# A change to a kernel

A Trainium2 kernel in raw Bass. Each change is traced through the code before it is run; then its result is given, and at the end why.

## The inputs

The reference program's inputs, by name, type and shape:

~~~text
L0_attn_x: float32 [4, 512, 256]
L0_attn_W_K: float32 [16, 128, 256]
L0_attn_W_Q: float32 [16, 128, 256]
L0_attn_W_V: float32 [16, 128, 256]
L0_attn_W_O: float32 [256, 2048]
L0_ffn_down_w: float32 [256, 128]
L0_ffn_down_b: float32 [128]
L0_ffn_up_w: float32 [128, 256]
L0_ffn_up_b: float32 [256]
L0_ffn_router_w: float32 [256, 8]
L0_ffn_router_b: float32 [8]
L0_ffn_shared_w1: float32 [128, 128]
L0_ffn_shared_b1: float32 [128]
L0_ffn_shared_w2: float32 [128, 128]
L0_ffn_shared_b2: float32 [128]
L0_ffn_core_w: float32 [256, 256]
L0_ffn_core_b: float32 [256]
L0_ffn_e0_w1: float32 [128, 128]
L0_ffn_e0_b1: float32 [128]
L0_ffn_e0_w2: float32 [128, 128]
L0_ffn_e0_b2: float32 [128]
L0_ffn_e1_w1: float32 [128, 256]
L0_ffn_e1_b1: float32 [256]
L0_ffn_e1_w2: float32 [256, 128]
L0_ffn_e1_b2: float32 [128]
L0_ffn_e2_w1: float32 [128, 384]
L0_ffn_e2_b1: float32 [384]
L0_ffn_e2_w2: float32 [384, 128]
L0_ffn_e2_b2: float32 [128]
L0_ffn_e3_w1: float32 [128, 512]
L0_ffn_e3_b1: float32 [512]
L0_ffn_e3_w2: float32 [512, 128]
L0_ffn_e3_b2: float32 [128]
L0_ffn_e4_w1: float32 [128, 128]
L0_ffn_e4_b1: float32 [128]
L0_ffn_e4_w2: float32 [128, 128]
L0_ffn_e4_b2: float32 [128]
L0_ffn_e5_w1: float32 [128, 256]
L0_ffn_e5_b1: float32 [256]
L0_ffn_e5_w2: float32 [256, 128]
L0_ffn_e5_b2: float32 [128]
L0_ffn_e6_w1: float32 [128, 384]
L0_ffn_e6_b1: float32 [384]
L0_ffn_e6_w2: float32 [384, 128]
L0_ffn_e6_b2: float32 [128]
L0_ffn_e7_w1: float32 [128, 512]
L0_ffn_e7_b1: float32 [512]
L0_ffn_e7_w2: float32 [512, 128]
L0_ffn_e7_b2: float32 [128]
L0_c: float32 [4, 256]
L0_wmod: float32 [256, 1536]
~~~

## The kernel

This version passes the check below. Parts that the changes do not touch are left out, as marked.

~~~python
from contextlib import ExitStack
import concourse.bass as bass
from concourse import mybir
F32 = mybir.dt.float32
F32R = mybir.dt.float32r
U32 = mybir.dt.uint32
ALU = mybir.AluOpType
ACT = mybir.ActivationFunctionType
AX = mybir.AxisListType
B, S, D, H, DH = 4, 512, 256, 16, 128
NU = B * H
NG = 4
HID = [128, 256, 384, 512, 128, 256, 384, 512]
NC = sum(HID) // 128
ORDER = [3, 2, 0, 1, 4, 5, 6, 7]
PLACE = [n for n, e in enumerate(ORDER) for _ in range(HID[e] // 128)]
LAG = 3
FIRST_ACC = 6
EULER = 2.718281828459045
WARM = 60, 16, 12
INV = 1.0 / float(DH) ** 0.5
BIG = 3.0e38
F_W1, F_DOWN, F_CORE, F_SH1, F_SH2, F_UP, F_RT = 0, 2560, 2816, 3328, 3456, 3584, 3840
F_END = 3856
W2_END = NC * 128
C_ID, C_MASK, C_EXM, C_IOTA, C_COST, C_RB, C_ONE, C_END = 0, 128, 640, 800, 808, 816, 824, 832
B_DOWN, B_SH1, B_B1, B_SH2, B_END = 0, 1, 2, 22, 23
P_OFF = [0, 128, 384, 768]
S_AT = [(1, 0), (2, 256), (1, 128), (0, 0)]
S_ORDER = [(1, [0, 2]), (0, [3]), (2, [1])]
T_BLK = [(0, 4), (4, 3), (8, 2), (7, 1)]
def unit(u):
    return u // 16, (u % 16) // 4, u % 4
def attention_plan():
    pre, post = {}, {}
    fill = {}
    def put(where, i, *events):
        where.setdefault(i, []).extend(events)
# ... lines 39 to 68 left out
        for ev in events:
            if ev[0] == "wh":
                loads.setdefault(i + 1, []).append(ev[1] + 2)
    for i in range(NU - 3):
        steps = list(fill.get(i, []))
        def add(*events):
            for ev in events:
                plan.append(ev)
                if steps and ev[0] in ("S", "q", "wo", "z", "v"):
                    plan.extend(steps.pop(0))
# ... lines 79 to 93 left out
    at = {}
    def put(t, j, *events):
        at.setdefault((t, j), []).extend(events)
# ... lines 97 to 122 left out
        def at_(i, *events):
            put(*divmod(i, NC + 1), *events)
# ... lines 125 to 160 left out
def EXP_OF(n):
    t, j = divmod(n, NC + 1)
    return t, (0 if j == 0 else 1 + PLACE[j - 1])
MISC = {"h": True, "q": True, "k": True, "v": True, "z": True, "wo": False, "h2": True, "r": False,
        "dn": True, "up": False, "wt": False, "D": False, "mg": False, "ms": False, "dt": False}
BY_V = (0, 1, 21, 22)
ACT_NM = ((0, 1), (1, 0), (1, 1))
OWN = [("acc", B - 1, 8)]
def build(nc, x, ct, wmod, wat, wfa, wfb, cst, bcol, b2, ub, cb, out, scr, scw):
    attention = attention_plan()
    plan = attention + ffn_plan()
    use, rd, last_of, bank_no, used_before = {}, {}, {}, {}, {}
    for n, ev in enumerate(plan):
        if ev[0] in MISC:
# ... lines 175 to 188 left out
    with ExitStack() as ctx:
        def sb(name, cols, dt=F32, parts=128):
            return ctx.enter_context(nc.sbuf_tensor(name, [parts, cols], dt))
        def sem(name):
            return ctx.enter_context(nc.semaphore(name))
        hh, hl = sb("hh", 4096, F32R), sb("hl", 4096, F32R)
        W = [sb("W0", 8192, F32R), sb("W1", 8192, F32R)]
        X = sb("X", 4096)
        tmp = sb("tmp", 1024)
        fb = sb("fb", 1024)
        stage = sb("stage", 2048)
        cc = sb("cc", C_END)
        gab = sb("gab", 1024 + 1280)
        bc = sb("bc", B_END)
        rows = sb("rows", 128 + 1024, parts=8)
        oub = sb("oub", 256)
        modt = sb("modt", 32)
        sil = sb("sil", 24)
        mv = sb("mv", 8 + 24)
        rs = sb("rs", 16)
        sm = sb("sm", 4)
        nb = sb("nb", 4)
        ri = sb("ri", 4)
        wg = sb("wg", 128)
        rt = sb("rt", 256)
        ebase = sb("ebase", 32)
        ru = sb("ru", 32, U32)
        g0 = sb("g0", 20 + 160 + 8)
        Dz = sb("Dz", 128, mybir.dt.bfloat16)
        Dm = sb("Dm", 128, parts=8)
        g0z = sb("g0z", 320, F32R)
        with ExitStack() as att:
            def sa(name, cols, dt=F32):
                return att.enter_context(nc.sbuf_tensor(name, [128, cols], dt))
            qk = sa("qk", 2048, F32R)
            PB = sa("PB", 1280)
            pt0 = sa("pth0", 1280, F32R), sa("ptl0", 1280, F32R)
            vh, vl = sa("vh", 2048, F32R), sa("vl", 2048, F32R)
            pt1 = sa("pth1", 1280, F32R), sa("ptl1", 1280, F32R)
            pth, ptl = [pt0[0], pt1[0]], [pt0[1], pt1[1]]
            zt = sa("zt", 2048, F32R)
        ur = sb("ur", 2048, F32R)
        Gr = sb("Gr", 4096, F32R)
        gob = sb("gob", 256)
        ol, oh = sb("ol", 512, F32R), sb("oh", 512, F32R)
        sb("gap", 512)
        prod = sb("prod", 1024)
        gxh, gxl = sb("gxh", 2048, F32R), sb("gxl", 2048, F32R)
        PS = [ctx.enter_context(nc.psum_tensor(f"S{n}", [128, 512], F32)) for n in range(3)]
        PT = [ctx.enter_context(nc.psum_tensor(f"T{n}", [128, 512], F32)) for n in range(2)]
        M = [ctx.enter_context(nc.psum_tensor(f"M{n}", [128, 512], F32)) for n in range(3)]
        ident = cc[:, C_ID:C_ID + 128]
        Yt = gab[:, 1024:2304]
        mask = cc[:, C_MASK:C_MASK + 512]
        s_x = [sem(f"s_x{b}") for b in range(B)]
        s_xh, s_nb = sem("s_xh"), sem("s_nb")
        s_ct, s_wm, s_wm2, s_c, s_b, s_bc, s_g, s_gb = (sem(n) for n in ("s_ct", "s_wm", "s_wm2", "s_c", "s_b", "s_bc", "s_g", "s_gb"))
        s_st = [sem("s_st0"), sem("s_st1")]
        s_wh, s_wl, s_wd, s_w1 = sem("s_wh"), sem("s_wl"), sem("s_wd"), sem("s_w1")
        s_sil, s_mod, s_mc, s_gr, s_gd = (sem(n) for n in ("s_sil", "s_mod", "s_mc", "s_gr", "s_gd"))
        mf, mh, me = sem("mf"), sem("mh"), sem("me")
# ... lines 250 to 252 left out
        s_v, s_a, s_mh = sem("s_v"), sem("s_a"), sem("s_mh")
# ... lines 254 to 257 left out
        s_g0, s_gz, s_dt, s_dc = (sem(n) for n in ("s_g0", "s_gz", "s_dt", "s_dc"))
# ... lines 259 to 264 left out
        s_ws = [sem(f"s_ws{t}") for t in range(B)]
        s_wb = [sem(f"s_wb{n}") for n in range(4)]
        s_fin, s_out = sem("s_fin"), sem("s_out")
        def bank(ev):
            return (M + PT)[bank_no[ev]]
        def hi_done(eng, n):
            eng.wait_ge(s_w1, 1) if n == 1 else eng.wait_ge(s_wh, n + (n == 0))
        def lo_done(eng, n):
            if n in BY_V:
                eng.wait_ge(s_wd, 1 + BY_V.index(n))
            else:
                eng.wait_ge(s_wl, n - 1)
        def hT(b, k):
            s = slice(b * 1024 + k * 512, b * 1024 + k * 512 + 512)
            return hh[:, s], hl[:, s]
        def hTc(b, k, c):
            s = slice(b * 1024 + k * 512 + c * 128, b * 1024 + k * 512 + c * 128 + 128)
            return hh[:, s], hl[:, s]
        def wt(slot, at, n):
            return W[slot][:, at:at + n], W[slot][:, 4096 + at:4096 + at + n]
        def z_half(u, c2):
            e = u % 2
            return 2 * e + c2 if u // 2 % 2 == 0 else e + 2 * c2
        def zs(u):
            if u == NU - 2:
                both = ur[:, 1024:2048].rearrange("p (s a n) -> p s a n", s=2, a=2)
                return both[:, :, 0], both[:, :, 1]
            n, m = z_half(u, 0), z_half(u, 1)
            both = zt[:].rearrange("p (s a n) -> p s a n", s=4, a=2)[:, n:m + 1:m - n]
            return both[:, :, 0], both[:, :, 1]
        def zc(u, c2, c):
            if u == NU - 2:
                o = 1024 + c2 * 512 + 128 * c
                return ur[:, o:o + 128], ur[:, o + 256:o + 384]
            o = z_half(u, c2) * 512 + 128 * c
            return zt[:, o:o + 128], zt[:, o + 256:o + 384]
        def P_blocks(i, j0, n):
            a = P_OFF[i] + 128 * j0
            return PB[:, a:a + 128 * n].rearrange("p (j s c) -> p j c s", s=32, c=4)
        def Y_blocks(k, n):
            return Yt.rearrange("p (c k r) -> p k c r", c=4, k=10)[:, k:k + 3 * n - 2:3]
        def pt_block(t, j):
            k, n = T_BLK[j]
            return t[:].rearrange("p (b k r) -> p k b r", b=4, k=10)[:, k:k + n]
        def u_at(t):
            o = (t % 2) * 1024
            return ur[:, o:o + 512], ur[:, o + 512:o + 1024]
        def gx_at(t, k):
            o = (t % 2) * 1024 + k * 512
            return gxh[:, o:o + 512], gxl[:, o:o + 512]
        def acc_at(t):
            return stage[:, 1024 + (t % 2) * 512:1536 + (t % 2) * 512]
        def Gs(n):
            o = (n + 2) % 4 * 1024
            return Gr[:, o:o + 512], Gr[:, o + 512:o + 1024]
        def wb_at(i):
            o = (i % 4 > 1) * 512
            return (gab if i % 4 in (0, 3) else tmp)[:, o:o + 512]
        def wT(t):
            return rows[0:8, 128 + (t % 2) * 512:640 + (t % 2) * 512]
        def xn_at(ev):
            return stage[:, 0:1024] if ev[:2] in (("h2", 2), ("h2", 3)) else tmp[:]
        def lane(pair, a, n):
            return pair[0][:, a:a + n], pair[1][:, a:a + n]
        def piece(n):
            if n < 16:
                return wat[n // 4][:, (n % 4) * 1024:(n % 4) * 1024 + 1024], (n // 4) % 2, (n % 4) * 1024, 1024
            if n < 20:
                a = (n - 16) * 1024
                w = min(1024, F_END - a)
                return wfa[:, a:a + w], 0, a, w
            a = (n - 20) * 1024
            w = min(1024, W2_END - a)
            return wfb[:, a:a + w], 1, a, w
        def piece_after(n):
            if n < 8:
                return None
            if n < 20:
                return ("wo", 8 * (n // 4) - 9, 1)
            return (("q", NU - 1), ("k", NU - 1), ("v", NU // 2 - 1, 1))[n - 20]
# ... lines 345 to 347 left out
        def _(sp):
            def load(n):
                src, _, _, w = piece(n)
                sp.dma_start(stage[:, (n % 2) * 1024:(n % 2) * 1024 + w], src).then_inc(s_st[n % 2], 16)
            def load_x(b):
                sp.dma_start(X[:, b * 1024:b * 1024 + 1024], x[:, b * 1024:b * 1024 + 1024]).then_inc(s_x[b], 16)
            for n, done in enumerate((s_x[0], s_xh)):
                sp.dma_start(X[:, 512 * n:512 * n + 512], x[:, 512 * n:512 * n + 512]).then_inc(done, 16)
            sp.dma_start(cc[:, 0:128], cst[:, 0:128]).then_inc(s_id, 16)
            sp.dma_start(PB[:, 0:1024], wmod[:, 0:1024]).then_inc(s_wm, 16)
            load(0)
            load(1)
            sp.dma_start(cc[:, 128:], cst[:, 128:]).then_inc(s_c, 16)
            load_x(1)
            sp.dma_start(X[:, 2048:4096], wmod[:, 1024:3072]).then_inc(s_wm2, 16)
            for ev in plan:
                if ev[0] == "ms":
                    sp.wait_ge(mf, use[ev] + 1)
                    load_x(2)
                    load_x(3)
                elif ev[0] == "ld":
                    n = ev[1]
                    lo_done(sp, n - 2)
                    load(n)
                elif ev[0] == "wt":
                    t = ev[1]
                    sp.wait_ge(me, use[ev] + 1)
                    sp.dma_start(scw[8 * t:8 * t + 8, :], wT(t)).then_inc(s_ws[t], 16)
                elif ev[0] == "wl":
                    i = ev[1]
                    sp.wait_ge(s_ws[i // 8], 16)
                    if i in (0, 3):
                        sp.wait_ge(me, use[("wo", NU // 2 - 5 + 4 * (i == 3), 1)] + 1)
                    elif i < 3:
                        sp.wait_ge(mf, use[("h2", 1, 1)] + 1)
                    else:
                        sp.wait_ge(s_ac, acc_no[divmod(i - 4, 8)[0], (i - 4) % 8 + 1] + 1)
                    row = i // 8 * 8 + ORDER[i % 8]
                    sp.dma_start(wb_at(i), scw[row:row + 1, :].broadcast_to([128, 512])).then_inc(s_wb[i % 4], 16)
                elif ev[0] == "tr":
                    u = ev[1]
                    sp.wait_ge(s_ty, u + 1)
                    if u >= 2:
                        sp.wait_ge(mf, use[("z", u - 2)] + 1)
                    for b in range(4):
                        src = Yt[32 * b:32 * b + 32, :].rearrange("p (c n) -> p c n", c=4)
                        sp.dma_start(ptl[u % 2][:, 320 * b:320 * b + 320].bitcast(F32), src).then_inc(s_pt[u % 2], 16)
                elif ev == ("z", NU - 1):
                    sp.wait_ge(s_gd, 32)
                    sp.wait_ge(s_pt[1], 64 * (NU // 2))
                    flat = scr[1].rearrange("(o b) n -> o (b n)", o=1)
                    sp.dma_start(gab[:, 1024:2048], flat.broadcast_to([128, 1024])).then_inc(s_gb, 16)
                elif ev[0] == "up" and (ev[2] == 1 or ev[1] == B - 1):
                    _, t, c = ev
                    sp.wait_ge(s_fin, 2 * t + c + 1)
                    s = slice(t * 1024 + 512 * c * (t == B - 1), t * 1024 + 512 * (c + 1))
                    sp.dma_start(out[:, s], X[:, s]).then_inc(s_out, 16)
            sp.wait_ge(s_out, 16 * (B + 1))
        @block.gpsimd
        def _(pool):
            pool.memset(rs[:, 12:16], -0.5).then_inc(s_mh, 1)
            pool.memset(ebase[:], float(EULER)).then_inc(s_mh, 1)
            pool.dma_start(bc[:], bcol).then_inc(s_bc, 16)
            pool.dma_start(rows[:, 0:128], b2).then_inc(s_b, 16)
            pool.dma_start(oub[:], ub.broadcast_to([128, 256])).then_inc(s_b, 16)
            pool.dma_start(gab[:, 0:256], cb.broadcast_to([128, 256])).then_inc(s_b, 16)
            ln_no = 0
            for ev in plan:
                if ev[0] == "st" and ev[2] == 3:
                    if ln_no == 0:
                        pool.wait_ge(s_mh, 2)
                    pool.wait_ge(s_ve, ln_no + 1)
                    pool.tensor_tensor(rs[:, 4:8], rs[:, 0:4], rs[:, 12:16], ALU.pow).then_inc(s_r0, 1)
                    ln_no += 1
                if ev[0] == "mg":
                    rg, g1, g2 = rows[0:4, 640:1152], gab[0:4, 0:512], gab[0:4, 512:1024]
                    pool.wait_ge(s_ob, 2)
                    pool.wait_ge(me, use[ev] + 1)
                    pool.tensor_scalar(g2, rg, 0.0, 0.5, ALU.is_ge, ALU.subtract).then_inc(s_gr, 1)
                    pool.wait_ge(s_gr, 1)
                    pool.tensor_tensor(g1, rg, g2, ALU.mult).then_inc(s_gr, 1)
                    pool.wait_ge(s_gr, 2)
                    pool.tensor_scalar(g1, g1, 0.125, 4.0, ALU.max, ALU.mult).then_inc(s_gr, 1)
                    pool.wait_ge(s_gr, 3)
                    pool.tensor_tensor(rg, g1, g2, ALU.mult).then_inc(s_gr, 1)
                    pool.wait_ge(s_gr, 4)
                    for n in range(2):
                        pool.dma_start(scr[n], rows[0:4, 640 + 256 * n:896 + 256 * n]).then_inc(s_gd, 16)
                if ev[0] == "mh":
                    pool.wait_ge(s_gd, 32)
                    flat = scr[0].rearrange("(o b) n -> o (b n)", o=1)
                    pool.dma_start(gab[:, 0:1024], flat.broadcast_to([128, 1024])).then_inc(s_g, 16)
                if ev[0] == "acc" and ev[2] > 0 and ev not in OWN:
                    _, t, e = ev
                    i = 8 * t + e - 1
                    pool.wait_ge(s_ac, acc_no[(t, e)] + 1)
                    pool.wait_ge(s_pa, i) if i else None
                    pool.tensor_tensor(acc_at(t), acc_at(t), prod[:, (i % 2) * 512:(i % 2) * 512 + 512],
                                       ALU.add).then_inc(s_pa, 1)
                if ev[0] == "rp" or (ev[0] == "rs" and ev[2] == 9):
                    pool.wait_ge(s_rt, 15 * ev[1] + (3 if ev[0] == "rp" else 10))
# ... lines 449 to 453 left out
                if ev == ("wh", 1):
                    _, slot, a, w = piece(1)
                    pool.wait_ge(s_st[1], 16)
                    pool.tensor_copy(wt(slot, a, w)[0], stage[:, 1024:2048]).then_inc(s_w1, 1)
                if ev[0] == "wh" and ev[1] not in BY_V:
                    n = ev[1]
# ... lines 460 to 462 left out
                    pool.tensor_tensor(lo, stage[:, (n % 2) * 1024:(n % 2) * 1024 + w], hi.bitcast(F32),
                                       ALU.subtract).then_inc(s_wl, 1)
                if ev[0] == "wo":
                    _, p, c2 = ev
# ... lines 467 to 470 left out
                    pool.tensor_tensor(X[:, a:a + 512], X[:, a:a + 512], fb[:, c2 * 512:c2 * 512 + 512],
                                       ALU.add).then_inc(s_y, 1)
                if ev[0] == "pt":
                    u = ev[1]
                    for c in range(1 if u == NU - 2 else 2):
                        s = slice(640 * c, 640 * c + 640)
                        pool.wait_ge(s_ph, 2 * u + c + 1)
                        pool.tensor_tensor(ptl[u % 2][:, s], ptl[u % 2][:, s].bitcast(F32),
                                           pth[u % 2][:, s].bitcast(F32), ALU.subtract).then_inc(s_pl, 1)
                if ev[0] == "hs":
                    _, t, k = ev
# ... lines 482 to 484 left out
                    pool.wait_ge(s_xg, 2 * t + k)
                    pool.tensor_tensor(stage[:, 0:512], a.bitcast(F32), l.bitcast(F32), ALU.add).then_inc(s_hs, 1)
                if ev[0] == "xb":
                    t = ev[1]
# ... lines 489 to 492 left out
                    pool.wait_ge(s_gb, 16)
                    pool.tensor_tensor(gob[:], oub[:], g, ALU.mult).then_inc(s_xb, 1)
                    pool.wait_ge(s_xb, 2 * t + 1)
                    y = X[:, t * 1024:t * 1024 + 1024].rearrange("p (a n) -> p a n", a=4)
                    gg = gob[:].rearrange("p (a n) -> p a n", a=1)
                    pool.tensor_tensor(y, y, gg.broadcast_to([128, 4, 256]), ALU.add).then_inc(s_xb, 1)
                if ev[0] == "up" and ev[1] < B - 1:
                    _, t, c = ev
                    y = X[:, t * 1024 + c * 512:t * 1024 + c * 512 + 512]
                    pool.wait_ge(s_xb, 2 * t + 2)
                    pool.wait_ge(me, use[ev] + 1)
                    pool.tensor_tensor(y, y, fb[:, c * 512:c * 512 + 512], ALU.add).then_inc(s_fin, 1)
        @block.scalar
        def _(act):
            act.dma_start(sil[:, 0:8], ct).then_inc(s_ct, 16)
            def exps(u, ns):
                for n in ns:
                    bk, chunks = S_ORDER[n]
                    act.wait_ge(s_M, 3 * u + n + 1)
                    if u > 0 and n == 0:
                        act.wait_ge(s_ty, u)
                    for i in chunks:
                        w = 128 * (i + 1)
                        a = S_AT[i][1]
                        ins = act.activation(PB[:, P_OFF[i]:P_OFF[i] + w], PS[bk][:, a:a + w], ACT.Exp,
                                             bias=nb[:, i:i + 1], scale=-1.0, accum_out=sm[:, i:i + 1])
                    ins.then_inc(s_E, 1)
            for ev in plan:
# ... lines 521 to 524 left out
                elif kind == "b1":
                    act.wait_ge(s_bc, 16)
                    act.activation(g0[:, 0:20], bc[:, B_B1:B_B1 + 20], ACT.Gelu).then_inc(s_g0, 1)
                elif kind == "wh" and ev[1] != 1:
                    n = ev[1]
                    _, slot, a, w = piece(n)
                    act.wait_ge(s_st[n % 2], 16 * (n // 2 + 1))
                    if piece_after(n):
                        act.wait_ge(mf, use[piece_after(n)] + 1)
                    act.copy(wt(slot, a, w)[0], stage[:, (n % 2) * 1024:(n % 2) * 1024 + w]).then_inc(s_wh, 1)
                elif kind == "nm" and ev[1:] in ACT_NM:
                    _, n, k = ev
# ... lines 537 to 545 left out
                elif kind in ("h", "h2"):
# ... lines 547 to 552 left out
                    scale = modt[:, o + 8 + 4 * k + b:o + 9 + 4 * k + b]
                    act.activation(hT(b, k)[0], bank(ev)[:], ACT.Identity, bias=bias, scale=scale).then_inc(mh, 1)
                    act.activation(bank(ev)[:], bank(ev)[:], ACT.Identity, bias=bias, scale=scale).then_inc(s_v, 1)
                elif kind == "norm":
                    u = ev[1]
# ... lines 558 to 602 left out
                elif kind == "w1":
# ... lines 604 to 606 left out
                    if n == 2:
                        act.wait_ge(s_ty, NU)
                    act.wait_ge(s_f1, n + 1)
                    act.activation(Gs(n)[0], PS[n % 3][:], ACT.Gelu, bias=bias).then_inc(s_gh, 1)
                    act.activation(PS[n % 3][:], PS[n % 3][:], ACT.Gelu, bias=bias).then_inc(s_v, 1)
        @block.tensor
        def _(pe):
            def mm3(o, lhs, rhs, start, stop, **kw):
                pe.matmul(o, lhs[0], rhs[0], start=start, stop=False, **kw)
                pe.matmul(o, lhs[0], rhs[1], start=False, stop=False, **kw)
                return pe.matmul(o, lhs[1], rhs[0], start=False, stop=stop, **kw)
            pe.wait_ge(s_z, 1)
            def warm(n):
                for _ in range(n):
                    pe.matmul(PT[0][:, 0:128], Dz[:], Dz[:], start=True, stop=True)
            warm(WARM[0])
            ln_no = 0
            for ev in plan:
# ... lines 625 to 701 left out
                elif kind == "z":
# ... lines 703 to 705 left out
                    va = (u // 2 % 2) * 1024 + (u % 2) * 128
                    pe.wait_ge(s_pl, 2 * u + 2 - (u >= NU - 2))
                    if u == NU - 2:
                        pe.wait_ge(s_pv, 1)
# ... lines 710 to 744 left out
                elif kind == "w1":
# ... lines 746 to 751 left out
                    else:
                        pe.wait_ge(s_E, 3 * NU)
                    a = F_SH1 if j == 0 else F_W1 + 128 * (j - 1)
                    mm3(PS[n % 3][:], wt(0, a, 128), u_at(t), True, True).then_inc(s_f1, 1)
                elif kind == "w2":
                    n = ev[1]
                    t, j = divmod(n, NC + 1)
                    X_ = acc_no[EXP_OF(n)]
# ... lines 760 to 767 left out
                    if last:
                        ins.then_inc(s_o, 1)
                elif kind == "dta":
                    o = bank(("dt",))
                    if ev[1] == 0:
                        lo_done(pe, 22)
                        pe.wait_ge(s_gz, 1)
                        pe.wait_ge(me, use[used_before[("dt",)]] + 1)
                    for c in range(7 * ev[1], min(NC, 7 * ev[1] + 7)):
                        w = wt(1, 128 * c, 128)
                        g = g0z[:, 16 * c:16 * c + 16]
                        pe.matmul(o[:, 0:16], w[0], g, start=(c == 0), stop=False)
                        ins = pe.matmul(o[:, 0:16], w[1], g, start=False, stop=(c == NC - 1))
                    if ev[1] == 2:
                        ins.then_inc(s_dt, 1)
                elif kind == "dt":
                    pe.wait_ge(s_dc, 1)
                    pe.matmul(o[0:8, 128:256], g0[:, 180:188], ident, start=True, stop=False)
                    pe.matmul(o[0:8, 128:256], cc[0:8, C_ONE:C_ONE + 8], rows[0:8, 0:128],
                              start=False, stop=True).then_inc(mf, 1)
                elif kind == "wt":
                    t = ev[1]
                    pe.wait_ge(s_rt, 15 * t + 15)
                    for c in range(4):
                        ins = pe.transpose(o[0:8, 128 * c:128 * c + 128], wg[:, 32 * t + 8 * c:32 * t + 8 * c + 8],
                                           ident)
                    ins.then_inc(mf, 1)
                elif kind == "D":
                    t = ev[1]
                    pe.wait_ge(me, use[("wt", t)] + 1)
                    pe.wait_ge(me, use[("dt",)] + 1)
                    pe.matmul(o[:], Dm[0:8, :], wT(t), start=True, stop=True).then_inc(mf, 1)
                elif kind == "up":
                    _, t, c2 = ev
                    pe.wait_ge(s_xl, 2 * t + 2)
                    for c in range(2):
                        cx = 2 * c2 + c
                        oo = o[:, 256 * c:256 * c + 256]
                        for k in range(2):
                            mm3(oo, lane(gx_at(t, k), 128 * cx, 128), wt(0, F_CORE + 256 * k, 256), k == 0, False)
                        pe.wait_ge(s_oc, t + 1 + (c2 if t == B - 1 else 0))
                        ins = mm3(oo, lane((oh, ol), 128 * cx, 128), wt(0, F_UP, 256), False, True)
                    ins.then_inc(mf, 1)
        @block.vector
        def _(v):
            chain = [0]
            s_l = ctx.enter_context(nc.semaphore("s_l"))
            def link(ins):
                chain[0] += 1
                ins.then_inc(s_l, 1)
                v.wait_ge(s_l, chain[0])
            def bcast(ap, shape):
                return ap.broadcast_to(shape)
            def per(ap):
                return bcast(ap.rearrange("p (a n) -> p a n", n=1), [128, 4, 8])
            def router(ev, b, k):
# ... lines 824 to 830 left out
                if k == 0:
# ... lines 832 to 835 left out
                    link(v.tensor_tensor(L3, o[:, :, 0:8], bcast(rb, [128, 4, 8]), ALU.add))
                    v.tensor_tensor(L3, L3, o[:, :, 8:16], ALU.add).then_inc(me, 1)
                    v.wait_ge(me, use[ev] + 1)
                    return v.tensor_tensor(L3, L3, bcast(co, [128, 4, 8]), ALU.subtract)
# ... lines 840 to 862 left out
                if k == 10:
                    v.wait_ge(s_le, 5 * b + 5)
                    return v.tensor_scalar(ga_, ee, 1.0, None, ALU.add)
                if k == 11:
                    return v.reciprocal(ga_, ga_)
                if k == 12:
                    v.tensor_tensor(e3, io4, per(L[:, 0:32:8]), ALU.is_equal)
                    v.tensor_tensor(pr3, io4, per(L[:, 1:32:8]), ALU.is_equal)
                    return v.tensor_tensor(gb_, ga_, ee, ALU.mult)
                if k == 13:
                    v.tensor_tensor(e3, e3, per(ga_), ALU.mult)
                    return v.tensor_tensor(pr3, pr3, per(gb_), ALU.mult)
                return v.tensor_tensor(wg[:, 32 * b:32 * b + 32].rearrange("p (a n) -> p a n", a=4), e3, pr3, ALU.add)
            def silu():
                v.wait_ge(s_ct, 16)
                v.wait_ge(s_sil, 1)
                link(v.tensor_scalar(sil[:, 16:24], sil[:, 8:16], 1.0, None, ALU.add))
                link(v.reciprocal(sil[:, 16:24], sil[:, 16:24]))
                v.tensor_tensor(sil[:, 16:24], sil[:, 16:24], sil[:, 0:8], ALU.mult).then_inc(s_sil, 1)
            xv = 0
            for ev in plan:
                kind = ev[0]
                if kind == "mod0":
                    v.memset(Dz[:], 0).then_inc(s_z, 1)
                elif kind == "mod":
                    v.wait_ge(s_mod, 1)
                    v.tensor_copy(modt[:, 0:8], PS[0][:, 0:8])
                    v.tensor_scalar(modt[:, 8:16], PS[0][:, 8:16], 1.0, None, ALU.add).then_inc(s_mc, 1)
                elif kind == "mg":
                    v.wait_ge(s_b, 48)
                    v.wait_ge(s_bc, 16)
                    v.tensor_tensor(oub[:], oub[:], gab[:, 0:256], ALU.add).then_inc(s_ob, 1)
                    v.tensor_scalar(bc[:, B_SH2:B_SH2 + 1], bc[:, B_SH2:B_SH2 + 1], 0.1, None, ALU.mult).then_inc(s_ob, 1)
                    v.wait_ge(mf, use[ev] + 1)
                    v.tensor_copy(rows[0:4, 640:1152], bank(ev)[0:4, :]).then_inc(me, 1)
                elif kind == "ms":
                    v.wait_ge(mf, use[ev] + 1)
                    v.tensor_copy(modt[:, 16:24], bank(ev)[:, 0:8])
                    v.tensor_scalar(modt[:, 24:32], bank(ev)[:, 8:16], 1.0, None, ALU.add).then_inc(me, 1)
                elif kind == "wh" and ev[1] in BY_V:
                    n = ev[1]
                    _, slot, a, w = piece(n)
                    hi, lo = wt(slot, a, w)
                    hi_done(v, n)
                    v.tensor_tensor(lo, stage[:, (n % 2) * 1024:(n % 2) * 1024 + w], hi.bitcast(F32), ALU.subtract)\
                     .then_inc(s_wd, 1)
                elif kind == "silu":
                    silu()
                elif kind == "st":
# ... lines 912 to 931 left out
                    else:
                        v.wait_ge(s_st_, 3 * n + 3)
                        v.tensor_scalar(rs[:, 0:4], mv[:, 1:8:2], 1e-5, None, ALU.add).then_inc(s_ve, 1)
                elif kind == "nb":
                    n = ev[1]
                    v.wait_ge(s_r0, n + 1)
                    v.scalar_tensor_tensor(out=rs[:, 8:12], in0=mv[:, 0:8:2], scalar=-1.0, in1=rs[:, 4:8],
                                           op0=ALU.mult, op1=ALU.mult).then_inc(s_nb, 1)
                elif kind == "nm" and ev[1:] not in ACT_NM:
                    _, n, k = ev
# ... lines 942 to 953 left out
                elif kind in ("h", "h2"):
# ... lines 955 to 958 left out
                    v.wait_ge(s_v, xv)
                    v.tensor_tensor(lo, bank(ev)[:], hi.bitcast(F32), ALU.subtract).then_inc(me, 1)
                elif kind in ("q", "k", "v", "z"):
                    v.wait_ge(mh, rd[ev] + 1)
# ... lines 963 to 965 left out
                        hi, lo = qk[:, 1024:1536], qk[:, 1536:2048]
                    elif kind == "v":
                        o = (ev[1] % 2) * 1024 + ev[2] * 512
                        s = slice(o, o + 512)
                        hi, lo = vh[:, s], vl[:, s]
                    else:
                        hi, lo = zs(ev[1])
                    src = bank(ev)[:].rearrange("p (s n) -> p s n", s=2) if kind == "z" else bank(ev)[:]
                    v.tensor_tensor(lo, src, hi.bitcast(F32), ALU.subtract).then_inc(me, 1)
                elif kind == "S":
                    u = ev[1]
                    if u > 0:
                        v.wait_ge(s_E, 3 * u)
                    else:
                        v.wait_ge(s_c, 16)
                    for n, (bk, chunks) in enumerate(S_ORDER):
                        v.wait_ge(s_S, 3 * u + n + 1)
                        for i in chunks:
                            a, w = S_AT[i][1], 128 * (i + 1)
# ... lines 985 to 1004 left out
                elif ev == ("pt", NU - 2):
                    s = slice(640, 1280)
                    v.wait_ge(s_ph, 2 * NU - 2)
                    v.tensor_tensor(ptl[0][:, s], ptl[0][:, s].bitcast(F32), pth[0][:, s].bitcast(F32),
                                    ALU.subtract).then_inc(s_pv, 1)
                elif kind == "wo":
                    _, p, c2 = ev
# ... lines 1012 to 1018 left out
                    v.tensor_tensor(fb[:, c2 * 512:c2 * 512 + 512].rearrange("p (a n) -> p a n", a=2),
                                    bank(ev)[:].rearrange("p (a n) -> p a n", a=2), bcast(ga, [128, 2, 256]),
                                    ALU.mult).then_inc(me, 1)
                elif kind in ("r", "rs"):
                    b, k = ev[1], (0 if kind == "r" else ev[2])
# ... lines 1024 to 1026 left out
                elif kind == "d0":
# ... lines 1028 to 1030 left out
                    if k == 0:
                        v.wait_ge(s_g0, 1)
                        a = g0[:, 0:20].rearrange("p (a n) -> p a n", n=1)
                        ex = cc[:, C_EXM:C_EXM + 160].rearrange("p (a n) -> p a n", n=8)
                        v.tensor_tensor(gz, ex, bcast(a, [128, 20, 8]), ALU.mult).then_inc(s_d0, 1)
                    elif k == 1:
                        v.wait_ge(s_d0, 1)
                        v.tensor_copy(z3[:, :, 0:8], gz).then_inc(s_d0, 1)
                    else:
                        v.wait_ge(s_d0, 2)
                        v.tensor_tensor(z3[:, :, 8:16], gz, z3[:, :, 0:8].bitcast(F32), ALU.subtract).then_inc(s_gz, 1)
                elif kind == "dta" and ev[1] == 2:
                    o = bank(("dt",))
                    v.wait_ge(s_dt, 1)
                    link(v.tensor_copy(g0[:, 180:188], o[:, 0:8]))
                    v.tensor_tensor(g0[:, 180:188], g0[:, 180:188], o[:, 8:16], ALU.add).then_inc(s_dc, 1)
                elif kind == "dt":
                    o = bank(ev)
                    v.wait_ge(mf, use[ev] + 1)
                    v.tensor_copy(Dm[0:8, :], o[0:8, 128:256]).then_inc(me, 1)
                elif kind == "wt":
                    v.wait_ge(mf, use[ev] + 1)
                    if ev[1] == 0:
                        v.wait_ge(s_gd, 32)
                    elif ev[1] >= 2:
                        v.wait_ge(s_ws[ev[1] - 2], 16)
                        v.wait_ge(mf, use[("D", ev[1] - 2)] + 1)
                    v.tensor_copy(wT(ev[1]), bank(ev)[0:8, :]).then_inc(me, 1)
                elif kind == "D":
                    t = ev[1]
                    if t == 0:
                        v.wait_ge(s_pa, 8)
                        v.wait_ge(mf, use[ev] + 1)
                        v.tensor_tensor(acc_at(t), acc_at(t), bank(ev)[:], ALU.add).then_inc(me, 1)
                    else:
                        v.wait_ge(mf, use[ev] + 1)
                        if t >= 2:
                            v.wait_ge(s_oc, t - 1)
                        v.tensor_scalar(acc_at(t), bank(ev)[:], bc[:, B_SH2:B_SH2 + 1], None, ALU.add).then_inc(me, 1)
                elif kind == "acc" and ev not in OWN:
                    _, t, e = ev
                    n = acc_no[(t, e)]
                    v.wait_ge(s_o, n + 1)
                    if e == 0:
                        if t == 0:
                            v.wait_ge(s_wd, 1 + BY_V.index(21))
                            v.tensor_scalar(acc_at(t), PT[n % 2][:], 0.1, bc[:, B_SH2:B_SH2 + 1], ALU.mult,
                                            ALU.add).then_inc(s_ac, 1)
                        else:
                            v.wait_ge(me, use[("D", t)] + 1)
                            v.scalar_tensor_tensor(out=acc_at(t), in0=PT[n % 2][:], scalar=0.1, in1=acc_at(t),
                                                   op0=ALU.mult, op1=ALU.add).then_inc(s_ac, 1)
                    else:
                        i = 8 * t + e - 1
# ... lines 1085 to 1087 left out
                        v.tensor_tensor(prod[:, (i % 2) * 512:(i % 2) * 512 + 512], PT[n % 2][:], wb_at(i),
                                        ALU.mult).then_inc(s_ac, 1)
                elif kind == "o" and ev[1] == B - 1:
                    t, i = B - 1, 8 * B - 1
# ... lines 1092 to 1103 left out
                elif kind == "o":
# ... lines 1105 to 1110 left out
                    link(v.tensor_copy(oh[:], acc_at(t)))
                    v.tensor_tensor(ol[:], acc_at(t), oh[:].bitcast(F32), ALU.subtract).then_inc(s_oc, 1)
                elif kind == "dn":
                    v.wait_ge(mh, rd[ev] + 1)
                    xv += 1
                    v.wait_ge(s_v, xv)
                    hi, lo = u_at(ev[1])
                    v.tensor_tensor(lo, bank(ev)[:], hi.bitcast(F32), ALU.subtract).then_inc(me, 1)
                elif kind == "gx":
                    _, t, k = ev
# ... lines 1121 to 1123 left out
                    hi, lo = gx_at(t, k)
                    v.tensor_tensor(lo, stage[:, 512:1024], hi.bitcast(F32), ALU.subtract).then_inc(s_xl, 1)
                elif kind == "w1":
                    n = ev[1]
# ... lines 1128 to 1130 left out
                    hi, lo = Gs(n)
                    v.tensor_tensor(lo, PS[n % 3][:], hi.bitcast(F32), ALU.subtract).then_inc(s_gl, 1)
                elif kind == "up":
                    _, t, c2 = ev
# ... lines 1135 to 1142 left out
                    v.tensor_tensor(f, bank(ev)[:].rearrange("p (a n) -> p a n", a=2), bcast(g, [128, 2, 256]),
                                    ALU.mult).then_inc(me, 1)
                    if t == B - 1:
                        v.wait_ge(me, use[ev] + 1)
                        v.wait_ge(s_xb, 2 * t + 2)
                        y = X[:, t * 1024 + c2 * 512:t * 1024 + c2 * 512 + 512]
                        v.tensor_tensor(y, y, fbuf, ALU.add).then_inc(s_fin, 1)
def kernel(**inputs):
    import numpy as np
    import concourse.bacc as bacc
    from concourse.bass_utils import run_bass_kernel_spmd
    A = {k: np.asarray(v) for k, v in inputs.items()}
    f = "L0_ffn_"
    def rowsplit(w):
        k = w.shape[0] // 128
        return w.reshape(k, 128, -1).transpose(1, 0, 2).reshape(128, -1)
    def perhead(w):
        return w.reshape(4, 4, 128, 2, 128).transpose(0, 4, 3, 1, 2).reshape(4, 128, 1024)
# ... lines 1161 to 1166 left out
    b1 = np.concatenate([A[f"{f}e{e}_b1"].reshape(-1, 128).T for e in ORDER], 1)
    bcol = np.concatenate([A[f + "down_b"][:, None], A[f + "shared_b1"][:, None], b1,
                           A[f + "shared_b2"][:, None]], 1)
    b2 = np.stack([A[f"{f}e{e}_b2"] for e in range(8)])
    cst = np.zeros((128, C_END), np.float32)
    cst[:, C_ID:C_ID + 128] = np.eye(128)
    cst[:, C_MASK + 384:C_MASK + 512] = np.where(np.tril(np.ones((128, 128))) > 0, 0, -1e10)
    for c, n in enumerate(PLACE):
        cst[:, C_EXM + 8 * c:C_EXM + 8 * c + 8] = np.arange(8) != ORDER[n]
    cst[:, C_IOTA:C_IOTA + 8] = np.arange(8)
    cst[:, C_COST:C_COST + 8] = np.float32(1e-7) * (np.array(HID, np.float32) * 256)
    cst[:, C_ONE:C_ONE + 8] = 1
    cst[:, C_RB:C_RB + 8] = A[f + "router_b"][None]
    wm = A["L0_wmod"]
    wm = np.concatenate([wm[:, 0:768], wm[:, 1280:1536], wm[:, 768:1280]], 1)
    ins = {
        "x": rowsplit(A["L0_attn_x"].reshape(2048, 256)),
        "ct": rowsplit(np.ascontiguousarray(A["L0_c"].T)),
        "wmod": np.concatenate([rowsplit(wm[:, 0:512]), rowsplit(wm[:, 512:])], 1),
        "wat": wat, "wfa": wfa, "wfb": wfb, "cst": cst, "bcol": bcol, "b2": b2,
        "ub": A[f + "up_b"][None], "cb": A[f + "core_b"][None],
    }
    nc = bacc.Bacc("TRN2", target_bir_lowering=False, num_devices=1)
    arrays, aps = {}, {}
    for name, a in ins.items():
        arrays["in_" + name] = np.ascontiguousarray(a)
        aps[name] = nc.dram_tensor("in_" + name, a.shape, F32, kind="ExternalInput").ap()
    out = nc.dram_tensor("out_0", (128, 4096), F32, kind="ExternalOutput").ap()
    scr = nc.dram_tensor("scr", (2, 4, 256), F32, kind="Internal").ap()
    scw = nc.dram_tensor("scw", (8 * B, 512), F32, kind="Internal").ap()
# ... lines 1197 to 1201 left out
~~~

## The check

Each version is built for the chip and then run in the instruction-level simulator with its race detector on. The run must end, and the outputs must be finite and agree with the reference within bounds. A version can fail by a data race, a semaphore race, a deadlock, NaN or inf, wrong values, a read of memory that it has not written, or a refusal by the build. The simulator fills memory that was never written with NaN and refuses most reads of bytes that still belong to an earlier tile.

## Change 1, to the kernel above

~~~diff
--- before.py
+++ after.py
@@ -23,7 +23,7 @@
 F_W1, F_DOWN, F_CORE, F_SH1, F_SH2, F_UP, F_RT = 0, 2560, 2816, 3328, 3456, 3584, 3840
 F_END = 3856
 W2_END = NC * 128
-C_ID, C_MASK, C_EXM, C_IOTA, C_COST, C_RB, C_ONE, C_END = 0, 128, 640, 800, 808, 816, 824, 832
+C_ID, C_MASK, C_EXM, C_IOTA, C_COST, C_RB, C_ONE, C_SEL, C_END = 0, 128, 640, 800, 808, 816, 824, 832, 840
 B_DOWN, B_SH1, B_B1, B_SH2, B_END = 0, 1, 2, 22, 23
 P_OFF = [0, 128, 384, 768]
 S_AT = [(1, 0), (2, 256), (1, 128), (0, 0)]
@@ -200,7 +200,7 @@
         cc = sb("cc", C_END)
         gab = sb("gab", 1024 + 1280)
         bc = sb("bc", B_END)
-        rows = sb("rows", 128 + 1024, parts=8)
+        bx, rows_r = sb("bx", 128, parts=48), sb("rows", 1024, F32R, parts=96)
         oub = sb("oub", 256)
         modt = sb("modt", 32)
         sil = sb("sil", 24)
@@ -213,9 +213,9 @@
         rt = sb("rt", 256)
         ebase = sb("ebase", 32)
         ru = sb("ru", 32, U32)
-        g0 = sb("g0", 20 + 160 + 8)
+        g0 = sb("g0", 20 + 160)
         Dz = sb("Dz", 128, mybir.dt.bfloat16)
-        Dm = sb("Dm", 128, parts=8)
+        Dm = sb("Dm", 128, F32R, parts=96)
         g0z = sb("g0z", 320, F32R)
         with ExitStack() as att:
             def sa(name, cols, dt=F32):
@@ -231,8 +231,9 @@
         Gr = sb("Gr", 4096, F32R)
         gob = sb("gob", 256)
         ol, oh = sb("ol", 512, F32R), sb("oh", 512, F32R)
-        sb("gap", 512)
         prod = sb("prod", 1024)
+        wgw = sb("wgw", 512, F32R)
+        wf = sb("wf", 1024)
         gxh, gxl = sb("gxh", 2048, F32R), sb("gxl", 2048, F32R)
         PS = [ctx.enter_context(nc.psum_tensor(f"S{n}", [128, 512], F32)) for n in range(3)]
         PT = [ctx.enter_context(nc.psum_tensor(f"T{n}", [128, 512], F32)) for n in range(2)]
@@ -321,7 +322,9 @@
             o = (i % 4 > 1) * 512
             return (gab if i % 4 in (0, 3) else tmp)[:, o:o + 512]
         def wT(t):
-            return rows[0:8, 128 + (t % 2) * 512:640 + (t % 2) * 512]
+            return rows_r[0:96, (t % 2) * 512:512 + (t % 2) * 512]
+        def wF(t):
+            return wf[0:8, (t % 2) * 512:512 + (t % 2) * 512]
         def xn_at(ev):
             return stage[:, 0:1024] if ev[:2] in (("h2", 2), ("h2", 3)) else tmp[:]
         def lane(pair, a, n):
@@ -372,7 +375,7 @@
                 elif ev[0] == "wt":
                     t = ev[1]
                     sp.wait_ge(me, use[ev] + 1)
-                    sp.dma_start(scw[8 * t:8 * t + 8, :], wT(t)).then_inc(s_ws[t], 16)
+                    sp.dma_start(scw[8 * t:8 * t + 8, :], wF(t)).then_inc(s_ws[t], 16)
                 elif ev[0] == "wl":
                     i = ev[1]
                     sp.wait_ge(s_ws[i // 8], 16)
@@ -408,7 +411,7 @@
             pool.memset(rs[:, 12:16], -0.5).then_inc(s_mh, 1)
             pool.memset(ebase[:], float(EULER)).then_inc(s_mh, 1)
             pool.dma_start(bc[:], bcol).then_inc(s_bc, 16)
-            pool.dma_start(rows[:, 0:128], b2).then_inc(s_b, 16)
+            pool.dma_start(bx[0:8, :], b2).then_inc(s_b, 16)
             pool.dma_start(oub[:], ub.broadcast_to([128, 256])).then_inc(s_b, 16)
             pool.dma_start(gab[:, 0:256], cb.broadcast_to([128, 256])).then_inc(s_b, 16)
             ln_no = 0
@@ -420,7 +423,7 @@
                     pool.tensor_tensor(rs[:, 4:8], rs[:, 0:4], rs[:, 12:16], ALU.pow).then_inc(s_r0, 1)
                     ln_no += 1
                 if ev[0] == "mg":
-                    rg, g1, g2 = rows[0:4, 640:1152], gab[0:4, 0:512], gab[0:4, 512:1024]
+                    rg, g1, g2 = fb[0:4, 0:512], gab[0:4, 0:512], gab[0:4, 512:1024]
                     pool.wait_ge(s_ob, 2)
                     pool.wait_ge(me, use[ev] + 1)
                     pool.tensor_scalar(g2, rg, 0.0, 0.5, ALU.is_ge, ALU.subtract).then_inc(s_gr, 1)
@@ -432,7 +435,7 @@
                     pool.tensor_tensor(rg, g1, g2, ALU.mult).then_inc(s_gr, 1)
                     pool.wait_ge(s_gr, 4)
                     for n in range(2):
-                        pool.dma_start(scr[n], rows[0:4, 640 + 256 * n:896 + 256 * n]).then_inc(s_gd, 16)
+                        pool.dma_start(scr[n], fb[0:4, 256 * n:256 * n + 256]).then_inc(s_gd, 16)
                 if ev[0] == "mh":
                     pool.wait_ge(s_gd, 32)
                     flat = scr[0].rearrange("(o b) n -> o (b n)", o=1)
@@ -774,29 +777,28 @@
                         pe.wait_ge(s_gz, 1)
                         pe.wait_ge(me, use[used_before[("dt",)]] + 1)
                     for c in range(7 * ev[1], min(NC, 7 * ev[1] + 7)):
-                        w = wt(1, 128 * c, 128)
-                        g = g0z[:, 16 * c:16 * c + 16]
-                        pe.matmul(o[:, 0:16], w[0], g, start=(c == 0), stop=False)
-                        ins = pe.matmul(o[:, 0:16], w[1], g, start=False, stop=(c == NC - 1))
+                        both = W[1][:].rearrange("p (a n) -> p a n", a=2)[:, :, 128 * c:128 * c + 128]
+                        ins = pe.matmul(o[0:16, 0:256].rearrange("p (a n) -> p a n", a=2), g0z[:, 16 * c:16 * c + 16], both,
+                                        start=(c == 0), stop=(c == NC - 1))
                     if ev[1] == 2:
                         ins.then_inc(s_dt, 1)
                 elif kind == "dt":
                     pe.wait_ge(s_dc, 1)
-                    pe.matmul(o[0:8, 128:256], g0[:, 180:188], ident, start=True, stop=False)
-                    pe.matmul(o[0:8, 128:256], cc[0:8, C_ONE:C_ONE + 8], rows[0:8, 0:128],
+                    pe.matmul(o[0:8, 256:384], cc[32:48, C_SEL:C_SEL + 8], bx[32:48, :], start=True, stop=False)
+                    pe.matmul(o[0:8, 256:384], cc[0:8, C_ONE:C_ONE + 8], bx[0:8, :],
                               start=False, stop=True).then_inc(mf, 1)
                 elif kind == "wt":
                     t = ev[1]
                     pe.wait_ge(s_rt, 15 * t + 15)
                     for c in range(4):
-                        ins = pe.transpose(o[0:8, 128 * c:128 * c + 128], wg[:, 32 * t + 8 * c:32 * t + 8 * c + 8],
-                                           ident)
+                        ins = pe.matmul(o[0:96, 128 * c:128 * c + 128], wgw[:, 96 * c:96 * c + 96],
+                                        wgw[:, 384:512], start=True, stop=True)
                     ins.then_inc(mf, 1)
                 elif kind == "D":
                     t = ev[1]
                     pe.wait_ge(me, use[("wt", t)] + 1)
                     pe.wait_ge(me, use[("dt",)] + 1)
-                    pe.matmul(o[:], Dm[0:8, :], wT(t), start=True, stop=True).then_inc(mf, 1)
+                    pe.matmul(o[:], Dm[:], wT(t), start=True, stop=True).then_inc(mf, 1)
                 elif kind == "up":
                     _, t, c2 = ev
                     pe.wait_ge(s_xl, 2 * t + 2)
@@ -872,7 +874,14 @@
                 if k == 13:
                     v.tensor_tensor(e3, e3, per(ga_), ALU.mult)
                     return v.tensor_tensor(pr3, pr3, per(gb_), ALU.mult)
-                return v.tensor_tensor(wg[:, 32 * b:32 * b + 32].rearrange("p (a n) -> p a n", a=4), e3, pr3, ALU.add)
+                w = wg[:, 32 * b:32 * b + 32]
+                link(v.tensor_tensor(w.rearrange("p (a n) -> p a n", a=4), e3, pr3, ALU.add))
+                w4 = w.rearrange("p (c a n) -> p c a n", c=4, a=1)
+                o4 = wgw[:, 0:384].rearrange("p (c a n) -> p c a n", c=4, a=3)
+                if b:
+                    v.wait_ge(mf, use[("wt", b - 1)] + 1)
+                link(v.tensor_copy(o4[:, :, 0:2, 0:8], w4.broadcast_to([128, 4, 2, 8])))
+                return v.tensor_tensor(o4[:, :, 2:3, 0:8], w4, o4[:, :, 0:1, 0:8].bitcast(F32), ALU.subtract)
             def silu():
                 v.wait_ge(s_ct, 16)
                 v.wait_ge(s_sil, 1)
@@ -894,7 +903,7 @@
                     v.tensor_tensor(oub[:], oub[:], gab[:, 0:256], ALU.add).then_inc(s_ob, 1)
                     v.tensor_scalar(bc[:, B_SH2:B_SH2 + 1], bc[:, B_SH2:B_SH2 + 1], 0.1, None, ALU.mult).then_inc(s_ob, 1)
                     v.wait_ge(mf, use[ev] + 1)
-                    v.tensor_copy(rows[0:4, 640:1152], bank(ev)[0:4, :]).then_inc(me, 1)
+                    v.tensor_copy(fb[0:4, 0:512], bank(ev)[0:4, :]).then_inc(me, 1)
                 elif kind == "ms":
                     v.wait_ge(mf, use[ev] + 1)
                     v.tensor_copy(modt[:, 16:24], bank(ev)[:, 0:8])
@@ -972,6 +981,10 @@
                         hi, lo = zs(ev[1])
                     src = bank(ev)[:].rearrange("p (s n) -> p s n", s=2) if kind == "z" else bank(ev)[:]
                     v.tensor_tensor(lo, src, hi.bitcast(F32), ALU.subtract).then_inc(me, 1)
+                    if ev == ("z", NU - 3):
+                        v.tensor_scalar(wgw[:, 0:384], cc[:, 0:384], 0.0, None, ALU.mult)
+                        v.tensor_scalar(Dm[:], cc[0:96, 0:128], 0.0, None, ALU.mult)
+                        link(v.tensor_copy(wgw[:, 384:512], ident))
                 elif kind == "S":
                     u = ev[1]
                     if u > 0:
@@ -1042,12 +1055,15 @@
                 elif kind == "dta" and ev[1] == 2:
                     o = bank(("dt",))
                     v.wait_ge(s_dt, 1)
-                    link(v.tensor_copy(g0[:, 180:188], o[:, 0:8]))
-                    v.tensor_tensor(g0[:, 180:188], g0[:, 180:188], o[:, 8:16], ALU.add).then_inc(s_dc, 1)
+                    dx = bx[32:48, :]
+                    link(v.tensor_copy(dx, o[0:16, 0:128]))
+                    v.tensor_tensor(dx, o[0:16, 128:256], dx, ALU.add).then_inc(s_dc, 1)
                 elif kind == "dt":
                     o = bank(ev)
                     v.wait_ge(mf, use[ev] + 1)
-                    v.tensor_copy(Dm[0:8, :], o[0:8, 128:256]).then_inc(me, 1)
+                    link(v.tensor_copy(Dm[0:8, :], o[0:8, 256:384]))
+                    v.tensor_copy(Dm[64:72, :], o[0:8, 256:384])
+                    v.tensor_tensor(Dm[32:40, :], o[0:8, 256:384], Dm[0:8, :].bitcast(F32), ALU.subtract).then_inc(me, 1)
                 elif kind == "wt":
                     v.wait_ge(mf, use[ev] + 1)
                     if ev[1] == 0:
@@ -1055,7 +1071,9 @@
                     elif ev[1] >= 2:
                         v.wait_ge(s_ws[ev[1] - 2], 16)
                         v.wait_ge(mf, use[("D", ev[1] - 2)] + 1)
-                    v.tensor_copy(wT(ev[1]), bank(ev)[0:8, :]).then_inc(me, 1)
+                    o = bank(ev)
+                    link(v.tensor_copy(wT(ev[1]), o[0:96, :]))
+                    v.tensor_tensor(wF(ev[1]), o[0:8, :], wT(ev[1])[64:72, :].bitcast(F32), ALU.add).then_inc(me, 1)
                 elif kind == "D":
                     t = ev[1]
                     if t == 0:
@@ -1176,6 +1194,7 @@
     cst[:, C_IOTA:C_IOTA + 8] = np.arange(8)
     cst[:, C_COST:C_COST + 8] = np.float32(1e-7) * (np.array(HID, np.float32) * 256)
     cst[:, C_ONE:C_ONE + 8] = 1
+    cst[32:48, C_SEL:C_SEL + 8] = np.tile(np.eye(8), (2, 1))
     cst[:, C_RB:C_RB + 8] = A[f + "router_b"][None]
     wm = A["L0_wmod"]
     wm = np.concatenate([wm[:, 0:768], wm[:, 1280:1536], wm[:, 768:1280]], 1)
~~~

### Trace

1. The hunks, in order.
- Constants: `C_SEL` at 832, `C_END` 840, so `cc` grows by 8 columns.
- `rows` splits into `bx` (128 columns, 48 partitions) and F32R `rows_r` (1024 columns, 96 partitions).
- `g0` loses 8 columns. `Dm` becomes F32R on 96 partitions.
- The 512-column `gap` goes. `prod` moves down, and `wgw` (512) and `wf` (1024) come before `gxh`.
- `wT(t)` is 96 partitions of `rows_r`, and `wF(t)` is 8 partitions of `wf`. SP stores `wF`.
- `b2` loads into `bx[0:8]`. The gate scratch `rg` moves to `fb[0:4, 0:512]`.
- PE: `dta` swaps its operands, `dt` uses `C_SEL`, `wt` becomes four F32R matmuls, and `D` has K=96.
- DVE: router step 14 fills `wgw`, ("z", 61) zeroes `wgw` and `Dm`, and `dta`, `dt` and `wt` are evacuated differently.
- Host: `cst[32:48, C_SEL]` holds two stacked 8x8 identities.

2. Space. Before the attention stack, `cc` adds 32 B, `g0` gives back 32 B, and `bx` plus `rows_r` take 512 + 4096 = 4608 B, as `rows` did. Attention tensors take 2048+1280+2560+4096+2560+2048 = 14592 columns. The overlay ends at 2048+4096+256+1024+1024+512+1024+4096 = 14080. That is below 14592, so the peak does not rise.

3. Overlay addresses, in columns from `qk`. Attention: PB 2048, pth0 3328, ptl0 4608, vh 5888, vl 7936, pth1 9984, ptl1 11264, zt 12544. New: `prod` 7424-8448, `wgw` 8448-8960, `wf` 8960-9984, `gxh` 9984-12032, `gxl` 12032-14080. So `wgw` lies on vl[512:1024], `wf` on vl[1024:2048], and `prod[0:512]` on vh[1536:2048].

4. Does the zeroing of `wgw` at ("z", 61) hit live vl? `va = (u // 2 % 2) * 1024 + (u % 2) * 128`: u=61 gives 128, in the lower half. u=62 and 63 have u//2=31 and use the upper half. The last reader of vl[512:1024] is therefore z(61). DVE waits `mh` for its hi copy, which follows the PE result. `v.wait_ge(mh, rd[ev] + 1)` closes it.

5. Do `wf` and `prod` hit live v data? Both touch the upper half, which z(63) reads. `prod` is first written at acc (0,1). That needs `s_o` of the fourth expert chunk, n=4. `Gs(2)` already needs `s_ty` at NU, the point from which z(63)'s transposed P is moved. `wf` is first written at ("wt", 0). DVE runs its events in order, so both are safe if ("z", 63) stands earlier in the plan. The plan builders are partly left out, so the order is not printed. The `mf` wait of ("wt", 0) alone would not give it. This stays a residual risk.

6. `gxl` for t=0, k=1 covers zt[0:512], z half 0. Unit 60 (`2*e + c2` = 0, 1) was its last user, since unit 62 lives in `ur`. For t=1 it covers halves 1 and 2, with half 1 used by unit 63 in wo(31). The feed of batch 1 to its up-projection belongs to a later FFN round. No printed line contradicts this.

7. Gate scratch in `fb`. DVE copies the bank into `fb[0:4, 0:512]` and increments `me`. Pool waits `me`, works through `s_gr`, and stores to `scr` with `s_gd`. The printed next user of `fb` is wo, which multiplies by the gates in `gab`. Those come by the DMA behind `pool.wait_ge(s_gd, 32)`, so the DMA read of `fb` precedes the data that wo needs. wo's wait line itself is left out.

8. `dta`. lhsT is `g0z[:, 16c:16c+16]` and the moving operand is [128, 2, 128], so the output is 16 partitions by 256 columns, within one bank. Rows 0-7 are hi gelu and 8-15 lo; columns 0-127 use W hi and 128-255 W lo. `dx` adds the column halves into `bx[32:48]` with a link between. The second op reads one PSUM and one SBUF input, which is legal. `C_SEL` sums rows j and j+8. The value equals the old product with its transpose.

9. `dt` has two matmuls in one group, K=16 at partitions 32-47, then K=8 at partitions 0-7, both into `o[0:8, 256:384]`. They lie in different row tiles. The Trainium skill's PSUM page warns that two TensorE writes from different row tiles into one bank and quadrant can collide on the chip. Does it fail here? The old pair was K=128 and K=8, which overlapped in rows, so this is new exposure. TensorE matmuls start and complete in program order by the tensor engine page, so a model that executes them in order adds correctly. Whether the simulator flags this pair is not stated. It stays as a second residual risk. Reads of `cc[32:48]` and `bx` are fed by `s_c`, `s_b` and `s_dc`, partly through DVE.

10. Split of D. `Dm[0:8]` is hi, linked. `Dm[64:72]` is hi again, and `Dm[32:40]` is D minus hi. The last carries `me`, behind the others on a strict FIFO engine. Other rows were zeroed at z(61) by `v.tensor_scalar(Dm[:], cc[0:96, 0:128], 0.0, ...)`, from finite constants. This needs `dt` after z(61). `dta` needs `lo_done(pe, 22)`, and piece 22 waits for v(31). The exact place is left out.

11. Router step 14. `w4` is [128,4,1,8], broadcast to [128,4,2,8]. `o4` splits 384 as 4 x 3 x 32, and three free dimensions are legal. Blocks 0 and 1 get hi and block 2 gets lo; columns 8-31 of each stay zero. Links separate the dependent ops. The rewrite waits `mf` of ("wt", b-1), so PE has read the old contents. Could that wait deadlock? Only if the wt of batch b-1 is planned after step 14 of batch b and needs something later from DVE. The printed lines show no such order.

12. `wt`: lhsT is `wgw[:, 96c:96c+96]` and the moving operand is the 128-column identity, giving 96 x 128 per c and 512 columns in one bank. `start=True` four times clears bits, not data, and nothing accumulates. Rows 0-7 and 32-39 are hi and 64-71 lo. `wF = o[0:8] + wT[64:72]` has one PSUM and one SBUF input, so the two-SBUF quadrant rule does not apply. `link` orders the copy first.

13. `D` contracts 96 rows: hi·hi (0-7), lo D·hi w (32-39), hi D·lo w (64-71), with zeros elsewhere. Both sides have all 96 partitions written, so no NaN enters. Dropping lo·lo is negligible. `wF(t)` reuse waits `s_ws[t-2]`, and `wT(t)` reuse waits `mf` of D(t-2).

14. Initial reads at z(61): `ident` and `cc[:, 128:384]` were loaded at the start. DVE waited `s_c` at S(0) and depends on PE transposes that use `ident`. `wgw`, `Dm` and `rows_r` are written by F32R-typed ops before the F32R matmuls.

15. Weighing. The arithmetic, shapes, spaces and printed waits agree. The riskiest new access is `wgw` over vl at z(61), closed by the `mh` wait there. Two doubts remain: a race through `wf` or `prod` if ("wt", 0) or acc (0,1) is planned before z(63), and the row-tile pair in `dt`. Neither is shown by a printed line, so a pass is forecast, with a data race as the likeliest failure.

Verdict before the run: it passes the check (chance of passing: 66 in 100).

### Result

The version failed with a data race.

~~~text
PsumBankConflict: PSUM bank conflict (core 0): PE WRITE(M2) and the earlier PE WRITE(M2) both use PSUM bank 7, partitions 0-31, and nothing orders them: the earlier instruction is PE instruction #4176 and engine PE is only synchronized with PE instructions through #4169. PSUM collision: two Tensor Engine matmuls from different row tiles (stationary operands at SBUF partitions 32 and 0, tiling mode 32x32) write the same PSUM bank quadrant (partitions 0-7 and 0-7) without ordering. The PE array runs different row tiles of one tiling mode concurrently; on trn2 this is NRT error 1004 (PSUM_COLLISION) at 4 or more fp32 columns per matmul and silently wrong sums at 1-2 columns.
Prior Instruction I-8553 :  PE Matmult wait:S[s_dc]>=1 out=[dt.float32@M2_set+256:[[512, 8], [1, 128]]] in=[dt.float32@bx_set+4096:[[128, 16], [1, 128]], dt.float32@cc_set+27712:[[840, 16], [1, 8]]] start_tensor_calc=True stop_tensor_calc=False tile_size=(32, 32) tile_position=(32, 0) 
Current Instruction I-8554 :  PE Matmult out=[dt.float32@M2_set+256:[[512, 8], [1, 128]]] in=[dt.float32@bx_set:[[128, 8], [1, 128]], dt.float32@cc_set+824:[[840, 8], [1, 8]]] start_tensor_calc=False stop_tensor_calc=True tile_size=(32, 32) tile_position=(0, 0)  update:S[mf]++1
  Fil
~~~

## Trying a fix

Step 9 found it: I-8553 is the K=16 `C_SEL` matmul at partition 32, I-8554 the K=8 `C_ONE` one at 0, both into M2, bank 7, unordered. The message is cut after "Fil". One matmul over 24 adjacent partitions of one row tile removes the pair without a wait.

~~~diff
--- before.py
+++ after.py
@@ -201,5 +201,5 @@
         gab = sb("gab", 1024 + 1280)
         bc = sb("bc", B_END)
-        bx, rows_r = sb("bx", 128, parts=48), sb("rows", 1024, F32R, parts=96)
+        bx, rows_r = sb("bx", 128, parts=56), sb("rows", 1024, F32R, parts=96)
         oub = sb("oub", 256)
         modt = sb("modt", 32)
@@ -412,5 +412,5 @@
             pool.memset(ebase[:], float(EULER)).then_inc(s_mh, 1)
             pool.dma_start(bc[:], bcol).then_inc(s_bc, 16)
-            pool.dma_start(bx[0:8, :], b2).then_inc(s_b, 16)
+            pool.dma_start(bx[48:56, :], b2).then_inc(s_b, 16)
             pool.dma_start(oub[:], ub.broadcast_to([128, 256])).then_inc(s_b, 16)
             pool.dma_start(gab[:, 0:256], cb.broadcast_to([128, 256])).then_inc(s_b, 16)
@@ -785,7 +785,6 @@
                 elif kind == "dt":
                     pe.wait_ge(s_dc, 1)
-                    pe.matmul(o[0:8, 256:384], cc[32:48, C_SEL:C_SEL + 8], bx[32:48, :], start=True, stop=False)
-                    pe.matmul(o[0:8, 256:384], cc[0:8, C_ONE:C_ONE + 8], bx[0:8, :],
-                              start=False, stop=True).then_inc(mf, 1)
+                    pe.matmul(o[0:8, 256:384], cc[32:56, C_SEL:C_SEL + 8], bx[32:56, :],
+                              start=True, stop=True).then_inc(mf, 1)
                 elif kind == "wt":
                     t = ev[1]
@@ -1196,4 +1195,5 @@
     cst[:, C_ONE:C_ONE + 8] = 1
     cst[32:48, C_SEL:C_SEL + 8] = np.tile(np.eye(8), (2, 1))
+    cst[48:56, C_SEL:C_SEL + 8] = 1
     cst[:, C_RB:C_RB + 8] = A[f + "router_b"][None]
     wm = A["L0_wmod"]
~~~

Rows 32-47 still add the two `dta` halves, and rows 48-55 multiply `b2` by ones, so the sum is unchanged. All 24 rows are written, `mf` still rises once, and 56 partitions cost no more bytes per partition. `s_dc` orders the DVE writes, and DVE's `s_b` wait covers `b2`. The main risk is an overlay race in `wf`, `prod` or `gxl` that the stop hid; a pass is likelier than not. Chance of passing: 79 in 100.

The patched version passed the check.

The pass confirms that the row-tile pair in `dt` was the fault, though the patched version was not run on a chip. One K=24 matmul cures it and keeps the split and the sum over `b2`, with no wait added. That DVE's `s_b` wait covers `b2` rests on "mg" standing before "dta" in the plan, and the lines that set that order are left out. The `C_ONE` columns and their host line stay without a printed reader. The pass does not test the host line or the moved load alone.

## Why change 1 failed

The Trainium skill's PSUM page decides the case: two TensorE writes from different row tiles of one tiling mode must not be in flight together in one bank and quadrant. In the passing kernel the first matmul contracted 128 partitions (`g0[:, 180:188]`, `ident`), so the two were not different row tiles of one mode.

On a chip the fault would be real: for such a pair the page reports error 1004 at 4 or more fp32 columns per matmul, and this output has 128. This kernel itself was not run on a chip.

The trace in hindsight. Step 9 found the exact pair, the old K=128 form and the warning, then discounted it with "TensorE matmuls start and complete in program order" and kept it only as a residual risk. That order does not protect this case, because the same PSUM page says that such writes raise the collision. Both start partitions and the 128-column output were printed, and the missing wait was visible, so the rule applied directly.

Step 15 then said of this pair that no printed line showed it, which is false.

Step 5 is also incomplete: `prod` occupies columns 7424-8448, so it covers vl[0:512] (lower half) as well as vh[1536:2048]. Its open doubt over `wf` and `prod` against z(63) is not a fault that any run met; the patched version keeps those buffers and accesses.

To carry over. When two TensorE matmuls of one tiling mode have operands in different SBUF row tiles, whether or not they accumulate, check whether they write one PSUM bank and quadrant with no wait between. A change that splits or narrows a matmul can make such a pair. TensorE program order does not excuse such a pair.
